# A change to a kernel

A Trainium2 kernel in raw Bass. Each change is traced through the code before it is run; then its result is given, and at the end why.

## The inputs

From the reference program:

~~~python
kernel_name = 'mk_vit_tower_cls_d1_tok_img768_r4_fcd72c'
~~~

The reference program's inputs, by name, type and shape:

~~~text
x: float32 [4, 3, 512, 192]
cls_tok: float32 [1, 1, 192]
L0_tok_freq_bands: float32 [6]
L0_tok_W: float32 [192, 6912]
L0_attn_w_qkv: float32 [192, 768]
L0_attn_temp: float32 [12, 1]
L0_attn_w_out: float32 [768, 192]
L0_attn_b_out: float32 [192]
L0_ffn_gate_w: float32 [8, 192]
L0_ffn_shared_gate: float32 [2, 768, 192]
L0_ffn_shared_up: float32 [2, 768, 192]
L0_ffn_shared_down: float32 [2, 192, 768]
L0_ffn_routed_gate: float32 [8, 768, 192]
L0_ffn_routed_up: float32 [8, 768, 192]
L0_ffn_routed_down: float32 [8, 192, 768]
~~~

## The kernel

This version passes the check below. Parts that the changes do not touch are left out, as marked.

~~~python
from contextlib import ExitStack, contextmanager
import numpy as np
# ... lines 3 to 8 stand in the diff
ACT = mybir.ActivationFunctionType
AX_X = mybir.AxisListType.X
B, SEQ, D = 4, 512, 192
P = 128
NX = B * SEQ
NT = NX // P + 1
CLS = NT - 1
T = NX + B
TPB = SEQ // P
KH = D // 2
BANDS = 6
VALS = 3 * D
XB = VALS // P
LEFT = VALS - XB * P
STEPS = XB * BANDS + BANDS // 2
HALF = NX // 2
HT_ = HALF // P
NH, DH = 12, 64
INNER = NH * DH
CH = INNER // P
HPC = P // DH
# ... lines 30 to 40 stand in the diff
    def __call__(self, ins):
        ins.then_inc(self.sem, 1)
# ... lines 43 to 45 left out
    def loop(self, trips, links):
        before = self.loops
        with self.eng.Fori(0, trips) as i:
            self.loops = before + i * links
            first = self.count
            yield i
# ... lines 52 to 71 stand in the diff
        tri, o = at("tri", [P, P], o)
        stats, o = at("stats", [P, NT, 6], o)
        mean_var, o = at("mean_var", [P, NT, 2], o)
        std, o = at("std", [P, NT], o)
        rstd, o = at("rstd", [P, NT], o)
        gate_sb, o = at("gate_sb", [KH, 2, NE], o)
# ... lines 78 to 95 stand in the diff
        slot, o = at("slot", [P, 2, NT], o, I32)
        tiles_i, o = at("tiles_i", [P, NE], o, I32)
        tiles_f, o = at("tiles_f", [P, 3, NE], o)
        expert_f, o = at("expert_f", [1, SLOT_TILES], o)
# ... lines 100 to 107 stand in the diff
        feat = []
        for r in range(RING):
            t_, o = at(f"feat{r}", [P, 2, HALF], o)
            feat.append(t_)
        turns, o = at("turns", [P, HALF], o, I32)
        phase = []
        for r in range(RING):
            t_, o = at(f"phase{r}", [P, 2, HALF], o)
            phase.append(t_)
        freq_sb, o = at("freq_sb", [P, BANDS + BANDS // 2], o)
        w_qkv_sb, o = at("w_qkv_sb", [KH, 2, INNER], o)
        w_out_sb, o = at("w_out_sb", [P, CH, D], o)
        heads_sb, o = at("heads_sb", [P, CH, NH], o)
# ... lines 121 to 126 stand in the diff
        w_sq, o = at("w_sq", [P, 2, CH, SEQ + 1], o)
        wp, o = at("wp", [P, CH, SEQ + 1], o)
        scratch, o = at("scratch", [P, SEQ], o)
        w_out_b, o = at("w_out_b", [P, CH, D], o)
# ... lines 131 to 135 left out
        soft, o = at("soft", [NH, 4], o)
        dots, o = at("dots", [P, CH], o)
# ... lines 138 to 166 stand in the diff
        assert o <= xn_at
        o = experts_at
        sh_silu1, o = at("sh_silu1", [P, 2, SEQ], o)
        sh_h1, o = at("sh_h1", [P, 2, SEQ], o)
        gat, o = at("gat", [P, 2, NT, D], o)
        ps = ctx.enter_context(nc.psum_tensor("ps", [P, 8, 512], F32))
        def sem(name):
            return ctx.enter_context(nc.semaphore(name))
        s_const = sem("constants_loaded")
        s_x = [sem(f"x_{name}_loaded") for name in ("first_block", "half0", "half1")]
        s_wtok = [sem(f"w_tok_{name}_loaded") for name in ("first", "rest")]
# ... lines 178 to 193 left out
        s_xnt = sem("normalised_columns_ready")
# ... lines 195 to 202 left out
        s_pb = sem("pi_spread")
        s_pbe = sem("pi_spread_used")
# ... lines 205 to 210 stand in the diff
        s_mask = sem("mask_ready")
        s_cnt = sem("counts_ready")
        s_slot = sem("slots_ready")
# ... lines 214 to 220 stand in the diff
        s_dn = sem("shared_hidden_used")
        s_ya = sem("shared_out_added")
# ... lines 223 to 225 left out
        s_xte = sem("slot_columns_ready")
        s_rg = sem("routed_gate_up_ready")
        s_rs = sem("routed_silu_ready")
        s_rh = sem("routed_hidden_ready")
# ... lines 230 to 237 left out
        def tile_rows(t):
            return P if t < CLS else B
        def columns(t):
            return slice(t * P, t * P + tile_rows(t))
        def tiles_of(group, last):
            own = [group * TPB + t for t in range(TPB)]
            return own + [CLS] if group == (B - 1 if last else 0) else own
        def order(n, group):
            return group * TPB + (group > 0 and n == 0)
        def bank(n, group, j):
# ... lines 248 to 253 stand in the diff
                for c in blocks:
                    if c < XB:
                        sp.dma_start(x_sb[:, c, cols], x_t[c * P:(c + 1) * P, cols]).then_inc(done, 16)
                    else:
                        for part in range(P // LEFT):
                            sp.dma_start(x_sb[part * LEFT:(part + 1) * LEFT, XB, cols], x_t[XB * P:, cols]).then_inc(done, 16)
            sp.dma_start(freq_sb[:], freqs).then_inc(s_freq, 16)
# ... lines 261 to 263 left out
            sp.dma_start(ident[:], c_ident).then_inc(s_const, 16)
            sp.dma_start(h_res[0:B, CLS, :], cls4).then_inc(s_cls, 16)
            sp.dma_start(tri[:], c_tri).then_inc(s_const, 16)
            sp.dma_start(gate_sb[:], gate_t).then_inc(s_const, 16)
            sp.dma_start(iota_sb[:], c_iota).then_inc(s_const, 16)
            sp.dma_start(valid_sb[:], c_valid).then_inc(s_const, 16)
            sp.dma_start(w_qkv_sb[:], w_qkv).then_inc(s_attnw, 16)
            sp.dma_start(w_out_sb[:], w_out).then_inc(s_attnw, 16)
            sp.dma_start(heads_sb[:], c_heads).then_inc(s_attnw, 16)
            sp.dma_start(spread_sb[:], c_spread).then_inc(s_attnw, 16)
            sp.dma_start(temp_sb[:], temp).then_inc(s_attnw, 16)
            sp.dma_start(bias_sb[:], b_out).then_inc(s_attnw, 16)
            sp.wait_ge(s_zero, 1)
# ... lines 277 to 293 stand in the diff
                    sp.wait_ge(s_xt, 2 * i + n + 1)
                    sp.dma_start(sx[:, n], slots_x[bass.ds((2 * i + 2 + n) * P, P), :]).then_inc(s_sxe[n], 16)
            for b in range(B):
                sp.wait_ge(s_ya, (B + 2) + b + 1)
                sp.dma_start(out[b, 1:, :].rearrange("(t p) d -> p t d", p=P), h_res[:, b * TPB:(b + 1) * TPB, :]).then_inc(s_out, 16)
            sp.wait_ge(s_ya, 2 * (B + 1) + 1)
            sp.dma_start(out[:, 0, :], h_res[0:B, CLS, :]).then_inc(s_out, 16)
            sp.wait_ge(s_out, 16 * (B + 1))
        @block.gpsimd
        def _(pool):
            nc.gpsimd.memset(zeros[:], 0.0).then_inc(s_zero, 1)
            pool.wait_ge(s_attnw, 16 * 6)
            for g in range(B):
                pool.wait_ge(s_xn, g + 1)
# ... lines 308 to 313 stand in the diff
                r = tile_rows(t)
                for j in range(2):
# ... lines 316 to 321 stand in the diff
            for t in range(NT):
                r = tile_rows(t)
                for j in range(2):
                    nc.gpsimd.indirect_dma_start(
                        gat[0:r, j, t, :], None, slots_y,
                        bass.IndirectOffsetOnAxis(ap=slot[0:r, j, t:t + 1], axis=0)).then_inc(s_gat[t // TPB], 16)
        @block.scalar
        def _(act):
# ... lines 330 to 335 left out
            def sines(step, r):
                act.wait_ge(s_turns, 2 * step + 2)
# ... lines 338 to 343 stand in the diff
                ins = nc.scalar.activation(std[:, first:first + TPB], mean_var[:, first:first + TPB, 1], ACT.Sqrt, bias=eps_sb[:])
                if CLS in own:
                    ins = nc.scalar.activation(std[0:B, CLS:CLS + 1], mean_var[0:B, CLS, 1:2], ACT.Sqrt, bias=eps_sb[0:B])
                ins.then_inc(s_std, 1)
            def norm_columns(n, group):
# ... lines 349 to 355 stand in the diff
                    nc.scalar.copy(w_sb[:, bass.ds(b % 2, 1), c, 0:SEQ], ps[:, c % 2:c % 2 + 1, :])
                    nc.scalar.activation(w_sq[:, bass.ds(b % 2, 1), c, 0:SEQ], ps[:, c % 2:c % 2 + 1, :], ACT.Square,
                                         accum_out=norm_sq[:, c:c + 1]).then_inc(s_qe, 1)
                act.wait_ge(s_q, b * (CH + 1) + CH + 1)
                nc.scalar.copy(w_sb[:, bass.ds(b % 2, 1), :, SEQ], ps[:, 2:3, 0:CH])
                nc.scalar.activation(w_sq[:, bass.ds(b % 2, 1), :, SEQ], ps[:, 2:3, 0:CH], ACT.Square).then_inc(s_qe, 1)
            def exponentials(b):
                act.wait_ge(s_mx, b + 1)
                nc.scalar.activation(pi[:, 0:SEQ + 1], lg[:], ACT.Exp, bias=soft[:, 0:1], accum_out=soft[:, 1:2]).then_inc(s_exp, 1)
            for half in range(2):
                for k in range(BANDS):
                    sines(half * STEPS + k, k % RING)
                if half:
                    deviations(0, 0)
                    deviations(0, 1)
# ... lines 371 to 376 stand in the diff
                for j in range(HT_):
                    nc.scalar.copy(h_res[:, half * HT_ + j, :], ps[:, j, 0:D]).then_inc(s_hrow, 1)
# ... lines 379 to 384 stand in the diff
            norm_columns(0, 3)
            with act.Fori(0, B - 1) as b:
# ... lines 387 to 389 left out
            for g in range(B):
                deviations(1, g)
                if g >= 1:
# ... lines 393 to 411 stand in the diff
            def store(j, n):
                act.wait_ge(s_rye, j + 2)
                act.dma_start(slots_y[bass.ds(j * P, P), :], sy[:, n]).then_inc(s_rst[n], 16)
            silu(0, 0)
# ... lines 416 to 428 left out
        def _(dve):
# ... lines 430 to 432 left out
            nc.vector.memset(ones[:], 1.0).then_inc(s_used, RING)
            nc.vector.memset(std[:], 1.0).then_inc(s_feat, 2 * RING)
            nc.vector.memset(rstd[:], 1.0).then_inc(s_ye, 1)
            nc.vector.memset(score[:], 0.0).then_inc(s_ya, 1)
            nc.vector.memset(top[:], 0.0).then_inc(s_rye, 1)
            nc.vector.memset(logit[:], 0.0).then_inc(s_dn, 2)
# ... lines 439 to 449 left out
            def deviation_inputs(n, group):
# ... lines 451 to 457 left out
                for t in own:
                    r = tile_rows(t)
                    last = nc.vector.bn_aggr(mean_var[0:r, t], stats[0:r, t])
                last.then_inc(s_var, 1)
            def normalise(n, group):
                own = tiles_of(group, n == 1)
# ... lines 464 to 468 left out
                for t in own:
                    r = tile_rows(t)
                    last = nc.vector.tensor_scalar(xn[0:r, t], h_res[0:r, t, :], mean_var[0:r, t, 0:1], rstd[0:r, t:t + 1],
                                                   ALU.subtract, ALU.mult)
                last.then_inc(s_xn, 1)
            for half in range(2):
                cols = slice(half * HALF, (half + 1) * HALF)
                dve.wait_ge(s_x[2 * half], 16 if half == 0 else 16 * (XB + 2))
# ... lines 477 to 483 left out
                else:
                    dve.wait_ge(s_x[1], 16 * (XB + 1))
                with link.loop(XB - 1, BANDS) as i:
                    for k in range(BANDS):
                        phases(half * STEPS + (i + 1) * BANDS + k, k % RING, x_sb[:, bass.ds(i + 1, 1), cols].rearrange("p a n -> p (a n)"), k)
                if half:
                    dve.wait_ge(s_zeroed, 16 * (SLOT_TILES // 4))
                    normalise(0, 0)
# ... lines 492 to 502 stand in the diff
                link(nc.vector.tensor_tensor(norm_sq[:], norm_sq[:], w_sq[:, bass.ds(b % 2, 1), :, SEQ].rearrange("p a c -> p (a c)"), ALU.add))
                link(nc.vector.tensor_scalar(norm_sq[:], norm_sq[:], 1e-24, None, ALU.max))
                link(nc.vector.reciprocal(inv_sq[:], norm_sq[:]))
                nc.vector.tensor_tensor(norm_lhs[:], heads_sb[:], inv_sq[:].rearrange("p (c a) -> p c a", a=1).to_broadcast([P, CH, NH]),
                                        ALU.mult).then_inc(s_nl, 1)
            def attend(b):
# ... lines 509 to 512 left out
                nc.vector.tensor_reduce(soft[:, 0:1], lg[:], AX_X, ALU.max, negate=True).then_inc(s_mx, 1)
# ... lines 514 to 518 left out
                nc.vector.reciprocal(pi[:, SEQ + 1:SEQ + 2], soft[:, 3:4]).then_inc(s_pi, 1)
                for c in range(CH):
                    dve.wait_ge(s_pb, b * CH + c + 1)
                    link(nc.vector.tensor_tensor(wp[:, c, 0:SEQ], ps[:, 6 + c % 2, :], w[:, c, 0:SEQ], ALU.mult))
                    nc.vector.scalar_tensor_tensor(out=scratch[:], in0=wp[:, c, 0:SEQ], scalar=1.0, in1=w[:, c, 0:SEQ],
                                                   op0=ALU.mult, op1=ALU.mult, accum_out=dots[:, c:c + 1]).then_inc(s_pbe, 1)
# ... lines 525 to 534 left out
                nc.vector.tensor_tensor(w_out_b[:], w_out_sb[:], neg_attn[:].rearrange("p (c a) -> p c a", a=1).to_broadcast([P, CH, D]),
                                        ALU.mult).then_inc(s_wo, 1)
            def attended(b):
                dve.wait_ge(s_y, b + 1)
                for t in range(TPB):
                    last = nc.vector.tensor_tensor(h_res[:, bass.ds(b * TPB + t, 1), :], y_tile(t).rearrange("p (a d) -> p a d", a=1),
                                                   h_res[:, bass.ds(b * TPB + t, 1), :], ALU.add)
                last.then_inc(s_ye, 1)
                dve.wait_ge(s_ye, b + 2)
                for t in range(TPB):
                    last = nc.vector.bn_stats(stats[:, bass.ds(b * TPB + t, 1)].rearrange("p a s -> p (a s)"),
# ... lines 546 to 558 left out
            nc.vector.tensor_tensor(h_res[0:B, CLS, :], ps[0:B, 0, 0:D], h_res[0:B, CLS, :], ALU.add).then_inc(s_ye, 1)
            dve.wait_ge(s_ye, B + 2)
# ... lines 561 to 567 stand in the diff
            link(nc.vector.tensor_reduce(row[:, 0], lg_ps, AX_X, ALU.max))
            nc.vector.tensor_tensor(logit[:], lg_ps, over_experts(row[:, 0]), ALU.subtract).then_inc(s_rm, 1)
            dve.wait_ge(s_re, 1)
            link(nc.vector.tensor_reduce(row[:, 1], score[:], AX_X, ALU.add))
            link(nc.vector.reciprocal(row[:, 2], row[:, 1]))
            link(nc.vector.tensor_tensor(score[:], score[:], over_experts(row[:, 2]), ALU.mult))
            def best_scores():
                for t in range(NT):
                    last = nc.vector.max(top[:, t], score[:, t])
                link(last)
            def best_experts():
                for t in range(NT):
                    last = nc.vector.max_index(top_at[:, t], top[:, t], score[:, t])
                link(last)
                link(nc.vector.tensor_copy(top_f[:], top_at[:]))
            def picks():
# ... lines 584 to 587 left out
                nc.vector.tensor_tensor(mask[:], pick[0][:], pick[1][:], ALU.add).then_inc(s_mask, 1)
# ... lines 589 to 591 left out
                for j in range(2):
                    last = nc.vector.tensor_tensor(weight[:, j], top[:, :, j], row[:, 0], ALU.mult)
                link(last)
            def places():
# ... lines 596 to 599 left out
                for e in range(NE):
                    last = nc.vector.tensor_tensor_scan(total[:, :, e], ones[:, 0:NT], place[:, :, e], 0.0, ALU.mult, ALU.add)
# ... lines 602 to 609 left out
            def slots():
# ... lines 611 to 616 left out
                link(nc.vector.tensor_tensor(before[:], tiles_f[0:1, 1:2].to_broadcast([1, SLOT_TILES, NE]),
                                             iota_sb[0:1, 0:SLOT_TILES].rearrange("p (t a) -> p t a", a=1).to_broadcast([1, SLOT_TILES, NE]), ALU.is_le))
                link(nc.vector.tensor_reduce(expert_f[:], before[:], AX_X, ALU.add))
                nc.vector.tensor_scalar(expert_i[:], expert_f[:], float(NE - 1), None, ALU.min).then_inc(s_te, 1)
# ... lines 621 to 628 stand in the diff
                    if own == 1:
                        h, y = h_res[0:B, CLS, :], y_tile(0, B)
                    else:
                        h, y = h_res[:, bass.ds(b * TPB + t, 1), :], y_tile(t).rearrange("p (a d) -> p a d", a=1)
                    last = nc.vector.scalar_tensor_tensor(out=h, in0=y, scalar=1.0 / NS, in1=h, op0=ALU.mult, op1=ALU.add)
                last.then_inc(s_ya, 1)
            for c in range(FC):
# ... lines 636 to 641 left out
                    picks()
                if c == 4:
# ... lines 644 to 664 stand in the diff
            slot_columns(0, 0)
            slot_columns(1, 1)
# ... lines 667 to 682 left out
            for b in range(B + 1):
                own = [b * TPB + t for t in range(TPB)] if b < B else [CLS]
                n = SEQ if b < B else B
                for c in range(FC):
                    hidden_chunk(B + 1 + b, c, n, sh_silu1, sh_h1)
                    if c == 2:
                        dve.wait_ge(s_gat[b], 16 * 2 * len(own))
                    if c in (2, 4):
                        for t in own:
                            r, j = tile_rows(t), c // 2 - 1
                            last = nc.vector.scalar_tensor_tensor(out=h_res[0:r, t], in0=gat[0:r, j, t], scalar=weight[0:r, j, t:t + 1],
# ... lines 694 to 697 left out
        def _(pe):
# ... lines 699 to 732 left out
            def project(b, chunks):
                for c in chunks:
                    if c >= 2:
                        pe.wait_ge(s_qe, b * (CH + 1) + c - 1)
                    for k in range(2):
                        ins = mm(ps[:, c % 2, :], w_qkv_sb[:, k, c * P:(c + 1) * P], xn_t[:, k, bass.ds(b * SEQ, SEQ)],
                                 start=k == 0, stop=k == 1)
                    ins.then_inc(s_q, 1)
            def project_class(b):
                for c in range(CH):
                    for k in range(2):
                        ins = mm(ps[:, 2, c:c + 1], w_qkv_sb[:, k, c * P:(c + 1) * P], xn_t[:, k, bass.ds(b + NX, 1)],
                                 start=k == 0, stop=k == 1)
                ins.then_inc(s_q, 1)
            def logits(b):
# ... lines 748 to 751 left out
                for c in range(CH):
                    ins = mm(ps[0:NH, 2, 32:33], norm_lhs[:, c], w_sq[:, half_, c, SEQ:SEQ + 1], start=c == 0, stop=c == CH - 1)
                ins.then_inc(s_lg, 1)
            def spread_pi(b):
                pe.wait_ge(s_pi, b + 1)
                for c in range(CH):
# ... lines 758 to 760 left out
                    mm(ps[:, 6 + c % 2, :], spread_sb[:, c], pi[:, 0:SEQ], start=True, stop=True).then_inc(s_pb, 1)
            def attention_out(b):
                pe.wait_ge(s_wo, 2 * b + 2)
                pe.wait_ge(s_ye, b + 1)
                for c in range(CH):
                    for t in range(TPB):
                        ins = mm(y_tile(t), wp[:, c, t * P:(t + 1) * P], w_out_b[:, c], start=c == 0 and t % 2 == 0, stop=c == CH - 1,
                                 skip_group_check=True)
                ins.then_inc(s_y, 1)
# ... lines 770 to 777 stand in the diff
            project_class(0)
            transposed_tokens(0, 2)
            transposed_tokens(0, 3)
            pe.wait_ge(s_xnt, NT)
# ... lines 782 to 793 left out
            for c in range(CH):
                ins = mm(ps[0:B, 0, 0:D], wp_cls[:, c], w_out_sb[:, c], start=c == 0, stop=c == CH - 1)
            ins.then_inc(s_y, 1)
            def router_logits(group):
                own = tiles_of(group, True)
                pe.wait_ge(s_xnt, NT + order(1, group) + len(own))
# ... lines 800 to 807 stand in the diff
            for g in range(1, B):
                transposed_tokens(1, g)
                router_logits(g - 1)
            router_logits(B - 1)
            def shared_gate_up(nth, c, s, tok, n):
# ... lines 813 to 821 stand in the diff
                if c == 0:
                    pe.wait_ge(s_ya, nth + 1)
                for t in range(-(-n // P)):
                    r = min(P, n - t * P)
                    ins = mm(y_tile(t, r), hidden[:, c % 2, t * P:t * P + r], sh_dn_sb[s][:, c], start=c == 0 and t % 2 == 0, stop=c == FC - 1,
                             skip_group_check=True)
                ins.then_inc(s_dn, 1)
            def shared_block(nth, s, tok, n, hidden):
                shared_gate_up(nth, 0, s, tok, n)
                for c in range(1, FC):
# ... lines 832 to 840 stand in the diff
                if c == 4:
                    pe.wait_ge(s_mask, 1)
                    masks = mask[:].rearrange("p t e -> p (t e)")
                    mm(ps[:, 6, 0:NT * NE], tri[:], masks, start=True, stop=True)
                    mm(ps[:, 7, 0:NT * NE], ones[:], masks, start=True, stop=True).then_inc(s_cnt, 1)
            shared_down(0, FC - 1, 0, SEQ, sh_h)
            with pe.Fori(1, B) as b:
                pe.wait_ge(s_h, b * FC)
                shared_block(b, 0, bass.ds(b * SEQ, SEQ), SEQ, sh_h)
            pe.wait_ge(s_h, B * FC)
# ... lines 851 to 858 stand in the diff
            def slot_transposes(n, loads):
                pe.wait_ge(s_sxe[n], 16 * loads)
                for k in range(2):
                    ins = nc.tensor.transpose(ps[0:KH, 3 * n, k * P:(k + 1) * P], sx[:, n, k * KH:(k + 1) * KH], ident[:])
                ins.then_inc(s_xt, 1)
# ... lines 864 to 871 stand in the diff
                pe.wait_ge(s_rye, j + 1)
                for c in range(FC):
                    ins = nc.tensor.transpose(ps[:, 6 + c // 4, (c % 4) * P:(c % 4 + 1) * P], hid[:, n, c * P:(c + 1) * P], ident[:])
                ins.then_inc(s_ht, 1)
            def down(j, n, e):
                pe.wait_ge(s_hte, j + 1)
                for c in range(FC):
# ... lines 879 to 885 stand in the diff
                if loads is not None:
                    slot_transposes(1 - n, loads)
# ... lines 888 to 894 stand in the diff
                e = [expert_of(2 * i + n) for n in range(3)]
                for n in range(2):
                    routed(2 * i + 1 + n, 1 - n, e[n + 1], e[n], i + 2)
            last = SLOT_TILES - 1
            e = [expert_of(last - 1), expert_of(last)]
# ... lines 900 to 906 stand in the diff
            pe.wait_ge(s_h, (2 * B + 1) * FC)
            shared_block(2 * B + 1, 1, slice(NX, T), B, sh_h1)
def _layouts(i):
# ... lines 910 to 913 left out
    def gate_up(g, u):
        both = np.concatenate([g, u], axis=1)
        return both.transpose(0, 2, 1).reshape(len(g), 2, KH, 2 * FF).transpose(0, 2, 1, 3)
# ... lines 917 to 920 left out
    return {
        "x_t": i["x"].reshape(NX, VALS).T,
        "freqs": np.concatenate([np.tile(f, (P, 1)), np.repeat(f.reshape(BANDS // 2, 2), LEFT, axis=1).T], axis=1),
        "w_tok": np.concatenate([full, left], axis=1),
        "cls4": np.tile(i["cls_tok"].reshape(1, D), (B, 1)),
        "w_qkv": i["L0_attn_w_qkv"].reshape(2, KH, INNER).transpose(1, 0, 2),
        "temp": i["L0_attn_temp"],
# ... lines 928 to 936 stand in the diff
        "c_heads": heads.reshape(CH, P, NH).transpose(1, 0, 2),
        "c_spread": heads.T.reshape(NH, CH, P),
        "c_iota": np.tile(np.concatenate([np.arange(SLOT_TILES), np.arange(NE)]).astype(np.float32), (P, 1)),
        "c_valid": (np.arange(P)[:, None] < np.where(np.arange(NT) < CLS, P, B)).astype(np.float32),
# ... lines 941 to 953 left out
~~~

## The check

Each version is built for the chip and then run in the instruction-level simulator with its race detector on. The run must end, and the outputs must be finite and agree with the reference within bounds. A version can fail by a data race, a semaphore race, a deadlock, NaN or inf, wrong values, a read of memory that it has not written, or a refusal by the build. The simulator fills memory that was never written with NaN and refuses most reads of bytes that still belong to an earlier tile.

## Change 1, to the kernel above

~~~diff
--- before.py
+++ after.py
@@ -3,6 +3,7 @@
 import concourse.bass as bass
 from concourse import mybir
 F32 = mybir.dt.float32
+F16 = mybir.dt.float16
 I32 = mybir.dt.int32
 U32 = mybir.dt.uint32
 ALU = mybir.AluOpType
@@ -30,11 +31,17 @@
 NE, NS = 8, 2
 FF = 768
 FC = FF // P
-EW = 2 * 2 * FF + FC * D
 SLOT_TILES = (2 * T - NE) // P + NE
 SLOTS = SLOT_TILES * P
 EPS = 1e-5
 RING = 3
+PIECE = 512
+GU_PIECES = 2 * 2 * FF // PIECE
+GU = 2 * 2 * FF
+X_UP = 4096.0
+NORM_PIECES = 2 * (XB - 1) * BANDS
+NORM = (NS + NE) * KH * GU // P // NORM_PIECES
+COLS = 6
 class Chain:
     def __init__(self, eng, sem):
         self.eng, self.sem, self.count, self.loops = eng, sem, 0, 0
@@ -52,20 +59,21 @@
             assert self.count == first + links, (self.count - first, links)
         self.loops = before
         self.count += links * (trips - 1)
-def vit_tower(nc, x_t, freqs, w_tok, cls4, w_qkv, temp, w_out, b_out, gate_t, sh_gu, sh_dn, ex_gu, ex_dn,
+def vit_tower(nc, x_t, freqs, w_tok, cls4, w_qkv, temp, w_out, b_out, gate_t, gu, sh_dn, ex_dn,
               c_ident, c_tri, c_heads, c_spread, c_iota, c_valid, out, slots_x, slots_y):
     ctx = ExitStack()
     base = -(-nc.sbuf_base // 32) * 32
     limit = nc.sbuf_base + nc.sbuf_bytes_remaining
     used = {}
     def at(name, shape, offset, dt=F32):
-        size = -(-int(np.prod(shape[1:])) * 4 // 32) * 32
+        size = -(-int(np.prod(shape[1:])) * (2 if dt == F16 else 4) // 32) * 32
         used[name] = nc.alloc_sbuf_tensor_at(name, shape, dt, offset=offset)
         assert offset + size <= limit, (name, offset + size, limit)
         return used[name], offset + size
     with ctx:
         o = base
         h_res, o = at("h_res", [P, NT, D], o)
+        x16, _ = at("x16", [KH, 2, 2, T], o, F16)
         xn_t, o = at("xn_t", [KH, 2, T], o)
         ident, o = at("ident", [P, P], o)
         ones, o = at("ones", [P, P], o)
@@ -78,18 +86,18 @@
         iota_sb, o = at("iota_sb", [P, SLOT_TILES + NE], o)
         valid_sb, o = at("valid_sb", [P, NT], o)
         before, _ = at("before", [1, SLOT_TILES, NE], o)
+        place, _ = at("place", [P, NT, NE], o)
         logit, o = at("logit", [P, NT, NE], o)
+        mask, _ = at("mask", [P, NT, NE], o)
         score, o = at("score", [P, NT, NE], o)
         top, o = at("top", [P, NT, 8], o)
+        total, _ = at("total", [P, NT, NE], o)
         top_at, o = at("top_at", [P, NT, 8], o, U32)
         top_f, o = at("top_f", [P, NT, 8], o)
         pick = []
         for j in range(2):
             t_, o = at(f"pick{j}", [P, NT, NE], o)
             pick.append(t_)
-        mask, o = at("mask", [P, NT, NE], o)
-        place, o = at("place", [P, NT, NE], o)
-        total, o = at("total", [P, NT, NE], o)
         row, o = at("row", [P, 4, NT], o)
         weight, o = at("weight", [P, 2, NT], o)
         slot_f, o = at("slot_f", [P, NT], o)
@@ -100,8 +108,13 @@
         expert_i, o = at("expert_i", [1, SLOT_TILES], o, I32)
         half_pi, o = at("half_pi", [P, 1], o)
         eps_sb, o = at("eps_sb", [P, 1], o)
+        peak, o = at("peak", [P, 2], o)
+        root, o = at("root", [P, 1], o)
+        w_up, o = at("w_up", [P, 1], o)
+        gu_down, o = at("gu_down", [P, 1], o)
         experts_at = o
-        rest_at = experts_at + NE * EW * 4
+        down_at = experts_at + (NE * GU + PIECE) * 4
+        rest_at = down_at + NE * FC * D * 4
         o = experts_at
         x_sb, o = at("x_sb", [P, XB + 1, NX], o)
         w_tok_sb, o = at("w_tok_sb", [P, STEPS, 2, D], o)
@@ -121,6 +134,8 @@
         spread_sb, o = at("spread_sb", [NH, CH, P], o)
         temp_sb, o = at("temp_sb", [NH, 1], o)
         bias_sb, o = at("bias_sb", [P, D], o)
+        stage, o = at("stage", [P, 2, NORM], o)
+        weight_norms, o = at("weight_norms", [P, NORM_PIECES], o)
         assert o <= limit - NT * D * 4
         o = experts_at
         w_sb, o = at("w_sb", [P, 2, CH, SEQ + 1], o)
@@ -138,29 +153,33 @@
         cls_dots, o = at("cls_dots", [P, CH], o)
         neg_attn, o = at("neg_attn", [P, CH], o)
         wp_cls, o = at("wp_cls", [P, CH, B], o)
-        ex_gu_sb = nc.alloc_sbuf_tensor_at("ex_gu_sb", [KH, NE, 2, 2 * FF], F32, offset=experts_at)
-        ex_dn_sb, o = at("ex_dn_sb", [P, NE, FC, D], experts_at + NE * 2 * 2 * FF * 4)
+        ex16 = nc.alloc_sbuf_tensor_at("ex16", [KH, NE * GU_PIECES * 2 * PIECE], F16, offset=experts_at)
+        ex_raw = nc.alloc_sbuf_tensor_at("ex_raw", [KH, NE, 2, 2 * FF], F32, offset=experts_at + PIECE * 4)
+        ex_dn_sb, o = at("ex_dn_sb", [P, NE, FC, D], down_at)
         assert o == rest_at
         xn_at = (limit - NT * D * 4) // 32 * 32
         xn, _ = at("xn", [P, NT, D], xn_at)
         zeros, _ = at("zeros", [P, 4, D], xn_at)
-        sh_at = rest_at
-        sh_gu_sb = [nc.alloc_sbuf_tensor_at("sh_gu0", [KH, 2, 2 * FF], F32, offset=sh_at), None]
-        sh_dn0, o = at("sh_dn0", [P, FC, D], sh_at + 2 * 2 * FF * 4)
+        sh_dn_sb, sh16, sh_raw = [], [], []
+        for i in range(NS):
+            t_, o = at(f"sh_dn{i}", [P, FC, D], rest_at)
+            sh_dn_sb.append(t_)
+            sh_raw.append(at(f"sh_raw{i}", [KH, 2, 2 * FF], o + PIECE * 4)[0])
+            t_, o = at(f"sh16_{i}", [KH, GU_PIECES, 2, PIECE], o, F16)
+            sh16.append(t_)
+        shared_end = o
+        cols_sb, _ = at("cols", [KH, COLS, 2, P], shared_end + PIECE * 4)
         sh_silu, o = at("sh_silu", [P, 2, SEQ], o)
         sh_h, o = at("sh_h", [P, 2, SEQ], o)
         assert o <= xn_at
         o = xn_at
         sx, o = at("sx", [P, 2, D], o)
         sx_t = [None, None]
-        sx_t[0], o = at("sx_t0", [KH, 2, P], o)
-        sx_t[1], o = at("sx_t1", [KH, 2, P], o)
+        sx_t[0], o = at("sx_t0", [KH, 2, 2, P], o, F16)
+        sx_t[1], o = at("sx_t1", [KH, 2, 2, P], o, F16)
         hid, o = at("hid", [P, 2, FF], o)
         sy, o = at("sy", [P, 2, D], o)
-        o = rest_at
-        sh_gu_sb[1], o = at("sh_gu1", [KH, 2, 2 * FF], o)
-        sh_dn1, o = at("sh_dn1", [P, FC, D], o)
-        sh_dn_sb = [sh_dn0, sh_dn1]
+        o = shared_end + PIECE * 4
         hid_t = [None, None]
         hid_t[0], o = at("hid_t0", [P, FC, P], o)
         hid_t[1], o = at("hid_t1", [P, FC, P], o)
@@ -205,6 +224,14 @@
         s_wo = sem("scaled_w_out_ready")
         s_y = sem("attention_out_ready")
         s_ye = sem("attention_out_added")
+        s_stage = [sem(f"weights_staged{i}") for i in range(2)]
+        s_norm = sem("weight_norms_taken")
+        s_peak = sem("weight_peak_ready")
+        s_peakt = sem("weight_peak_moved")
+        s_root = sem("weight_root_ready")
+        s_xl = sem("low_columns_ready")
+        s_split = [sem(f"shared{i}_weights_split") for i in range(NS)]
+        s_exsplit = sem("expert_weights_split")
         s_rl = sem("router_logits_ready")
         s_rm = sem("router_maximum_taken")
         s_re = sem("router_exp_ready")
@@ -214,7 +241,8 @@
         s_te = sem("tile_experts_ready")
         s_scat = sem("rows_scattered")
         s_shw = [sem(f"shared{i}_weights_loaded") for i in range(2)]
-        s_exw = sem("expert_weights_loaded")
+        s_exw = sem("expert_gate_up_loaded")
+        s_exd = sem("expert_down_loaded")
         s_gu = sem("shared_gate_up_ready")
         s_silu = sem("shared_silu_ready")
         s_h = sem("shared_hidden_ready")
@@ -248,6 +276,10 @@
             return 4 + (order(n, group) + j) % 4
         def y_tile(t, r=P):
             return ps[0:r, 4 + t // 2, (t % 2) * D:(t % 2 + 1) * D]
+        def high_part(high, raw):
+            return nc.vector.tensor_scalar(high, raw, w_up[0:KH], None, ALU.mult)
+        def low_part(low, high, raw):
+            return nc.vector.scalar_tensor_tensor(out=low, in0=raw, scalar=w_up[0:KH], in1=high, op0=ALU.mult, op1=ALU.subtract)
         @block.sync
         def _(sp):
             def load_x(blocks, cols, done):
@@ -277,17 +309,25 @@
             zero_rows = slots_x.rearrange("(n a p) d -> n p a d", p=P, a=4)
             for n in range(SLOT_TILES // 4):
                 sp.dma_start(zero_rows[n], zeros[:]).then_inc(s_zeroed, 16)
+            gu_flat = gu.rearrange("e k a n -> (e k a n)").rearrange("(p n) -> p n", p=P)
+            for n in range(2):
+                sp.dma_start(stage[:, n], gu_flat[:, n * NORM:(n + 1) * NORM]).then_inc(s_stage[n], 16)
+            with sp.Fori(1, NORM_PIECES // 2) as i:
+                for n in range(2):
+                    sp.wait_ge(s_norm, 2 * i + n - 1)
+                    sp.dma_start(stage[:, n], gu_flat[:, bass.ds((2 * i + n) * NORM, NORM)]).then_inc(s_stage[n], 16)
             sp.wait_ge(s_ye, B + 2)
-            sp.dma_start(sh_gu_sb[0][:], sh_gu[0]).then_inc(s_shw[0], 16)
+            sp.dma_start(sh_raw[0][:], gu[0]).then_inc(s_shw[0], 16)
             sp.dma_start(sh_dn_sb[0][:], sh_dn[0]).then_inc(s_shw[0], 16)
             for e in range(NE):
-                sp.dma_start(ex_gu_sb[:, e], ex_gu[e]).then_inc(s_exw, 16)
-                sp.dma_start(ex_dn_sb[:, e], ex_dn[e]).then_inc(s_exw, 16)
+                sp.dma_start(ex_raw[:, e], gu[NS + e]).then_inc(s_exw, 16)
+            for e in range(NE):
+                sp.dma_start(ex_dn_sb[:, e], ex_dn[e]).then_inc(s_exd, 16)
             sp.wait_ge(s_scat, 16 * 2 * NT)
             for n in range(2):
                 sp.dma_start(sx[:, n], slots_x[n * P:(n + 1) * P, :]).then_inc(s_sxe[n], 16)
             sp.wait_ge(s_ya, B + 2)
-            sp.dma_start(sh_gu_sb[1][:], sh_gu[1]).then_inc(s_shw[1], 16)
+            sp.dma_start(sh_raw[1][:], gu[1]).then_inc(s_shw[1], 16)
             sp.dma_start(sh_dn_sb[1][:], sh_dn[1]).then_inc(s_shw[1], 16)
             with sp.Fori(0, SLOT_TILES // 2 - 1) as i:
                 for n in range(2):
@@ -308,6 +348,12 @@
                 for t in tiles_of(g, False):
                     r = tile_rows(t)
                     nc.gpsimd.tensor_tensor(h_res[0:r, t], h_res[0:r, t], bias_sb[0:r, :], ALU.add).then_inc(s_hb, 1)
+            for g in range(B):
+                for j, t in enumerate(tiles_of(g, True)):
+                    at_, r = order(1, g) + j, tile_rows(t)
+                    pool.wait_ge(s_xnt, NT + at_ + 1)
+                    nc.gpsimd.tensor_tensor(x16[:, 1, :, columns(t)], cols_sb[:, at_ % COLS, :, 0:r], x16[:, 0, :, columns(t)],
+                                            ALU.subtract).then_inc(s_xl, 1)
             pool.wait_ge(s_slot, 2)
             pool.wait_ge(s_zeroed, 16 * (SLOT_TILES // 4))
             for t in range(NT):
@@ -316,6 +362,16 @@
                     nc.gpsimd.indirect_dma_start(
                         slots_x, bass.IndirectOffsetOnAxis(ap=slot[0:r, j, t:t + 1], axis=0),
                         xn[0:r, t, :], None).then_inc(s_scat, 16)
+            pool.wait_ge(s_shw[1], 32)
+            flat_raw = sh_raw[1][:].rearrange("p k n -> p (k n)")
+            for p in range(GU_PIECES):
+                raw, (high, low) = flat_raw[:, p * PIECE:(p + 1) * PIECE], (sh16[1][:, p, 0], sh16[1][:, p, 1])
+                nc.gpsimd.tensor_scalar(raw, raw, w_up[0:KH], None, ALU.mult).then_inc(s_split[1], 1)
+                pool.wait_ge(s_split[1], 3 * p + 1)
+                nc.gpsimd.tensor_copy(high, raw).then_inc(s_split[1], 1)
+                pool.wait_ge(s_split[1], 3 * p + 2)
+                nc.gpsimd.tensor_tensor(low, raw, high, ALU.subtract).then_inc(s_split[1], 1)
+                pool.wait_ge(s_split[1], 3 * p + 3)
             for n in range(2):
                 pool.wait_ge(s_rst[n], 16 * (SLOT_TILES // 2))
             pool.wait_ge(s_ry, SLOT_TILES)
@@ -338,6 +394,10 @@
                 act.wait_ge(s_used, step + 1)
                 nc.scalar.activation(feat[r][:, 0], phase[r][:, 0], ACT.Sin, scale=6.283185).then_inc(s_feat, 1)
                 nc.scalar.activation(feat[r][:, 1], phase[r][:, 1], ACT.Sin, bias=half_pi[:], scale=-6.283185).then_inc(s_feat, 1)
+            def norm_piece(c, k, half):
+                piece = half * (XB - 1) * BANDS + (c - 1) * BANDS + k
+                act.wait_ge(s_stage[k % 2], 16 * (half * (XB - 1) * BANDS // 2 + (c - 1) * (BANDS // 2) + k // 2 + 1))
+                nc.scalar.activation(stage[:, k % 2], stage[:, k % 2], ACT.Square, accum_out=weight_norms[:, bass.ds(piece, 1)]).then_inc(s_norm, 1)
             def deviations(n, group):
                 act.wait_ge(s_var, n * B + group + 1)
                 first, own = group * TPB, tiles_of(group, n == 1)
@@ -349,7 +409,16 @@
                 for j, t in enumerate(tiles_of(group, n == 1)):
                     r = tile_rows(t)
                     act.wait_ge(s_xnp, n * NT + order(n, group) + j + 1)
-                    nc.scalar.copy(xn_t[:, :, columns(t)], ps[0:KH, bank(n, group, j), 0:2 * r].rearrange("p (k n) -> p k n", k=2)).then_inc(s_xnt, 1)
+                    moved = ps[0:KH, bank(n, group, j), 0:2 * r].rearrange("p (k n) -> p k n", k=2)
+                    if n == 0:
+                        nc.scalar.copy(xn_t[:, :, columns(t)], moved).then_inc(s_xnt, 1)
+                        continue
+                    at_ = order(n, group) + j
+                    if at_ >= COLS:
+                        act.wait_ge(s_xl, at_ - COLS + 1)
+                        act.wait_ge(s_rl, at_ - COLS + 1)
+                    nc.scalar.mul(cols_sb[:, at_ % COLS, :, 0:r], moved, X_UP)
+                    nc.scalar.mul(x16[:, 0, :, columns(t)], moved, X_UP).then_inc(s_xnt, 1)
             def attention_columns(b):
                 for c in range(CH):
                     act.wait_ge(s_q, b * (CH + 1) + c + 1)
@@ -371,6 +440,7 @@
                 with act.Fori(1, XB) as c:
                     for k in range(BANDS):
                         sines(half * STEPS + c * BANDS + k, k % RING)
+                        norm_piece(c, k, half)
                 for k in range(BANDS // 2):
                     sines(half * STEPS + XB * BANDS + k, k % RING)
                 act.wait_ge(s_used, half * STEPS + STEPS + RING)
@@ -379,6 +449,8 @@
             deviations(0, 2)
             norm_columns(0, 0)
             deviations(0, 3)
+            act.wait_ge(s_peakt, 2)
+            nc.scalar.activation(root[:], ps[:, 3, P:P + 1], ACT.Sqrt).then_inc(s_root, 1)
             norm_columns(0, 1)
             attention_columns(0)
             norm_columns(0, 2)
@@ -393,19 +465,20 @@
                     norm_columns(1, g - 1)
             norm_columns(1, B - 1)
             act.wait_ge(s_rm, 1)
-            nc.scalar.activation(score[:], logit[:], ACT.Exp).then_inc(s_re, 1)
+            nc.scalar.activation(score[:], logit[:], ACT.Exp, scale=1.0 / X_UP).then_inc(s_re, 1)
             def shared(s, silu):
                 def block_(first, n):
                     for c in range(FC):
                         act.wait_ge(s_gu, first + c + 1)
-                        nc.scalar.activation(silu[:, c % 2, 0:n], ps[:, 2 * (c % 2), 0:n], ACT.Silu).then_inc(s_silu, 1)
+                        nc.scalar.activation(silu[:, c % 2, 0:n], ps[:, 2 * (c % 2), 0:n], ACT.Silu, scale=gu_down[:]).then_inc(s_silu, 1)
                 with act.Fori(0, B) as b:
                     block_((s * (B + 1) + b) * FC, SEQ)
                 block_((s * (B + 1) + B) * FC, B)
             shared(0, sh_silu)
             def silu(j, n):
                 act.wait_ge(s_rg, j + 1)
-                nc.scalar.activation(hid[:, n, :], ps[:, 3 * n:3 * n + 3, :].rearrange("p a n -> p (a n)")[:, 0:FF], ACT.Silu).then_inc(s_rs, 1)
+                nc.scalar.activation(hid[:, n, :], ps[:, 3 * n:3 * n + 3, :].rearrange("p a n -> p (a n)")[:, 0:FF], ACT.Silu,
+                                     scale=gu_down[:]).then_inc(s_rs, 1)
             def hidden_columns(j, n):
                 act.wait_ge(s_ht, j + 1)
                 nc.scalar.copy(hid_t[n][:], ps[:, 6:8, :].rearrange("p a n -> p (a n)")[:, 0:FF].rearrange("p (c n) -> p c n", c=FC)).then_inc(s_hte, 1)
@@ -492,11 +565,21 @@
                     normalise(0, 1)
                 for k in range(BANDS // 2):
                     phases(half * STEPS + XB * BANDS + k, k % RING, x_sb[:, XB, cols], BANDS + k)
+            dve.wait_ge(s_norm, NORM_PIECES)
+            nc.vector.tensor_reduce(peak[:, 0:1], weight_norms[:], AX_X, ALU.max).then_inc(s_peak, 1)
             dve.wait_ge(s_hrow, CLS)
             deviation_inputs(0, 2)
+            dve.wait_ge(s_peakt, 1)
+            link(nc.vector.tensor_reduce(peak[0:1, 1:2], ps[0:1, 3, 0:P], AX_X, ALU.max))
+            nc.vector.tensor_scalar(peak[0:1, 1:2], peak[0:1, 1:2], 1e-30, None, ALU.max).then_inc(s_peak, 1)
             deviation_inputs(0, 3)
             normalise(0, 2)
             normalise(0, 3)
+            dve.wait_ge(s_root, 1)
+            link(nc.vector.tensor_scalar(root[:].bitcast(I32), root[:].bitcast(I32), 0x7F800000, None, ALU.bitwise_and))
+            link(nc.vector.tensor_scalar(gu_down[:], root[:], 2.0 ** -14 / X_UP, None, ALU.mult))
+            link(nc.vector.reciprocal(w_up[:], root[:]))
+            link(nc.vector.tensor_scalar(w_up[:], w_up[:], 2.0 ** 14, None, ALU.mult))
             dve.wait_ge(s_attnw, 16 * 6)
             def norms(b):
                 dve.wait_ge(s_qe, b * (CH + 1) + CH + 1)
@@ -561,7 +644,16 @@
             deviation_inputs(1, B - 1)
             for g in range(B):
                 normalise(1, g)
-            dve.wait_ge(s_rl, 1)
+            dve.wait_ge(s_shw[0], 32)
+            flat_raw = sh_raw[0][:].rearrange("p k n -> p (k n)")
+            for p in range(GU_PIECES):
+                raw, (high, low) = flat_raw[:, p * PIECE:(p + 1) * PIECE], (sh16[0][:, p, 0], sh16[0][:, p, 1])
+                link(high_part(high, raw))
+                last = low_part(low, high, raw)
+                if p < GU_PIECES - 1:
+                    link(last)
+            last.then_inc(s_split[0], 1)
+            dve.wait_ge(s_rl, NT)
             lg_ps = ps[:, 3, 0:NT * NE].rearrange("p (t e) -> p t e", e=NE)
             def over_experts(x):
                 return x.rearrange("p (t a) -> p t a", a=1).to_broadcast([P, NT, NE])
@@ -621,8 +713,8 @@
             def hidden_chunk(nth, c, n, silu, hidden):
                 dve.wait_ge(s_silu, nth * FC + c + 1)
                 dve.wait_ge(s_dn, nth * FC + c + 1)
-                nc.vector.tensor_tensor(hidden[:, c % 2, 0:n], silu[:, c % 2, 0:n], ps[:, 2 * (c % 2) + 1, 0:n],
-                                        ALU.mult).then_inc(s_h, 1)
+                nc.vector.scalar_tensor_tensor(out=hidden[:, c % 2, 0:n], in0=ps[:, 2 * (c % 2) + 1, 0:n], scalar=gu_down[:],
+                                               in1=silu[:, c % 2, 0:n], op0=ALU.mult, op1=ALU.mult).then_inc(s_h, 1)
             def shared_out(nth, b, own):
                 dve.wait_ge(s_dn, nth * FC + FC + 2)
                 for t in range(own):
@@ -644,21 +736,39 @@
                     places()
             shared_out(0, 0, TPB)
             slots()
-            with dve.Fori(1, B) as b:
+            raw_flat = ex_raw[:].rearrange("p e k n -> p (e k n)")
+            per_block = NE * GU_PIECES // (B - 1)
+            dve.wait_ge(s_exw, 16 * NE)
+            with link.loop(B - 1, 2 * per_block - 1) as i:
                 for c in range(FC):
-                    hidden_chunk(b, c, SEQ, sh_silu, sh_h)
-                shared_out(b, b, TPB)
+                    hidden_chunk(i + 1, c, SEQ, sh_silu, sh_h)
+                    for p in range(c * per_block // FC, (c + 1) * per_block // FC):
+                        at_ = i * (per_block * PIECE) + p * PIECE
+                        raw = raw_flat[:, bass.ds(at_, PIECE)]
+                        high, low = ex16[:, bass.ds(at_ * 2, PIECE)], ex16[:, bass.ds(at_ * 2 + PIECE, PIECE)]
+                        link(high_part(high, raw))
+                        last = low_part(low, high, raw)
+                        if p < per_block - 1:
+                            link(last)
+                last.then_inc(s_exsplit, 1)
+                dve.wait_ge(s_exsplit, i + 1)
+                shared_out(i + 1, i + 1, TPB)
             for c in range(FC):
                 hidden_chunk(B, c, B, sh_silu, sh_h)
             shared_out(B, 0, 1)
             dve.wait_ge(s_scat, 16 * 2 * NT)
             def slot_columns(j, n):
                 dve.wait_ge(s_xt, j + 1)
-                nc.vector.tensor_copy(sx_t[n][:], ps[0:KH, 3 * n, 0:2 * P].rearrange("p (k n) -> p k n", k=2)).then_inc(s_xte, 1)
+                moved = ps[0:KH, 3 * n, 0:2 * P].rearrange("p (k n) -> p k n", k=2)
+                nc.vector.tensor_scalar(sx_t[n][:, 0], moved, X_UP, None, ALU.mult).then_inc(s_xte, 1)
+                dve.wait_ge(s_xte, 2 * j + 1)
+                nc.vector.scalar_tensor_tensor(out=sx_t[n][:, 1], in0=moved, scalar=X_UP, in1=sx_t[n][:, 0],
+                                               op0=ALU.mult, op1=ALU.subtract).then_inc(s_xte, 1)
             def routed_hidden(j, n):
                 dve.wait_ge(s_rs, j + 1)
                 up = ps[:, 3 * n:3 * n + 3, :].rearrange("p a n -> p (a n)")[:, FF:2 * FF]
-                nc.vector.tensor_tensor(hid[:, n], hid[:, n], up, ALU.mult).then_inc(s_rh, 1)
+                nc.vector.scalar_tensor_tensor(out=hid[:, n], in0=up, scalar=gu_down[:], in1=hid[:, n],
+                                               op0=ALU.mult, op1=ALU.mult).then_inc(s_rh, 1)
             def routed_out(j, n):
                 dve.wait_ge(s_ry, j + 1)
                 nc.vector.tensor_copy(sy[:, n], ps[:, 7, 256:256 + D]).then_inc(s_rye, 1)
@@ -770,8 +880,12 @@
             pe.wait_ge(s_const, 16 * 5)
             for j in range(4, HT_):
                 pe.wait_ge(s_hrow, HT_ + j + 1)
+            pe.wait_ge(s_peak, 1)
+            nc.tensor.transpose(ps[0:1, 3, 0:P], peak[:, 0:1], ident[:]).then_inc(s_peakt, 1)
             transposed_tokens(0, 0)
             transposed_tokens(0, 1)
+            pe.wait_ge(s_peak, 2)
+            mm(ps[:, 3, P:P + 1], ones[0:1], peak[0:1, 1:2], start=True, stop=True).then_inc(s_peakt, 1)
             pe.wait_ge(s_attnw, 16 * 6)
             pe.wait_ge(s_xnt, TPB + 1)
             project(0, range(CH))
@@ -800,8 +914,8 @@
                 for t in own:
                     r = tile_rows(t)
                     for k in range(2):
-                        ins = mm(ps[0:r, 3, t * NE:(t + 1) * NE], xn_t[:, k, columns(t)], gate_sb[:, k], start=k == 0, stop=k == 1)
-                if group == B - 1:
+                        ins = mm(ps[0:r, 3, t * NE:(t + 1) * NE], cols_sb[:, t % COLS, k, 0:r],
+                                 gate_sb[:, k], start=k == 0, stop=k == 1)
                     ins.then_inc(s_rl, 1)
             pe.wait_ge(s_ye, B + 2)
             transposed_tokens(1, 0)
@@ -813,9 +927,11 @@
                 if c >= 2:
                     pe.wait_ge(s_h, nth * FC + c - 1)
                 for u in range(2):
+                    piece, at_ = divmod(u * FF + c * P, PIECE)
                     for k in range(2):
-                        ins = mm(ps[:, 2 * (c % 2) + u, 0:n], sh_gu_sb[s][:, k, u * FF + c * P:u * FF + (c + 1) * P],
-                                 xn_t[:, k, tok], start=k == 0, stop=k == 1)
+                        for w, x in ((0, 0), (0, 1), (1, 0)):
+                            ins = mm(ps[:, 2 * (c % 2) + u, 0:n], sh16[s][:, k * (GU_PIECES // 2) + piece, w, at_:at_ + P],
+                                     x16[:, x, k, tok], start=k == w == x == 0, stop=k == w == 1)
                 ins.then_inc(s_gu, 1)
             def shared_down(nth, c, s, n, hidden):
                 pe.wait_ge(s_h, nth * FC + c + 1)
@@ -832,9 +948,10 @@
                     shared_gate_up(nth, c, s, tok, n)
                     shared_down(nth, c - 1, s, n, hidden)
                 shared_down(nth, FC - 1, s, n, hidden)
-            pe.wait_ge(s_shw[0], 32)
+            pe.wait_ge(s_split[0], 1)
+            pe.wait_ge(s_xl, NT)
+            shared_gate_up(0, 0, 0, slice(0, SEQ), SEQ)
             pe.wait_ge(s_rm, 1)
-            shared_gate_up(0, 0, 0, slice(0, SEQ), SEQ)
             for c in range(1, FC):
                 shared_gate_up(0, c, 0, slice(0, SEQ), SEQ)
                 shared_down(0, c - 1, 0, SEQ, sh_h)
@@ -851,8 +968,8 @@
             shared_block(B, 0, slice(NX, T), B, sh_h)
             pe.wait_ge(s_ya, B + 2)
             pe.wait_ge(s_te, 1)
-            pe.wait_ge(s_exw, 16 * 2 * NE)
-            gu_flat = ex_gu_sb[:].rearrange("p e k n -> p (e k n)")
+            pe.wait_ge(s_exd, 16 * NE)
+            pe.wait_ge(s_exsplit, B - 1)
             dn_flat = ex_dn_sb[:].rearrange("p e c d -> p (e c d)")
             def expert_of(j):
                 return pe.value_load(expert_i[0:1, bass.ds(j, 1)], min_val=0, max_val=NE - 1)
@@ -864,8 +981,10 @@
             def gate_up(n, e, parts):
                 for q in parts:
                     for k in range(2):
-                        ins = mm(ps[:, 3 * n + q, :], sx_t[n][:, k], gu_flat[:, bass.ds(e * (2 * 2 * FF) + (k * 2 * FF + q * 512), 512)],
-                                 start=k == 0, stop=k == 1)
+                        for x, w in ((0, 0), (0, 1), (1, 0)):
+                            at_ = ((k * (GU_PIECES // 2) + q) * 2 + w) * PIECE
+                            ins = mm(ps[:, 3 * n + q, :], sx_t[n][:, x, k], ex16[:, bass.ds(e * (2 * GU) + at_, PIECE)],
+                                     start=k == w == x == 0, stop=k == x == 1)
                 return ins
             def hidden_transposes(j, n):
                 pe.wait_ge(s_rh, j + 1)
@@ -879,7 +998,7 @@
                     ins = mm(ps[:, 7, 256:256 + D], hid_t[n][:, c], dn_flat[:, bass.ds(e * (FC * D) + c * D, D)], start=c == 0, stop=c == FC - 1)
                 ins.then_inc(s_ry, 1)
             def routed(j, n, e, e_before, loads):
-                pe.wait_ge(s_xte, j + 1)
+                pe.wait_ge(s_xte, 2 * j + 2)
                 gate_up(n, e, [0])
                 hidden_transposes(j - 1, 1 - n)
                 gate_up(n, e, [1, 2]).then_inc(s_rg, 1)
@@ -888,7 +1007,7 @@
                 down(j - 1, 1 - n, e_before)
             slot_transposes(0, 1)
             e = expert_of(0)
-            pe.wait_ge(s_xte, 1)
+            pe.wait_ge(s_xte, 2)
             gate_up(0, e, [0, 1, 2]).then_inc(s_rg, 1)
             slot_transposes(1, 1)
             with pe.Fori(0, SLOT_TILES // 2 - 1) as i:
@@ -900,7 +1019,7 @@
             routed(last, 1, e[1], e[0], None)
             hidden_transposes(last, 1)
             down(last, 1, e[1])
-            pe.wait_ge(s_shw[1], 32)
+            pe.wait_ge(s_split[1], 3 * GU_PIECES)
             with pe.Fori(0, B) as b:
                 pe.wait_ge(s_h, (B + 1 + b) * FC)
                 shared_block(B + 1 + b, 1, bass.ds(b * SEQ, SEQ), SEQ, sh_h1)
@@ -928,9 +1047,9 @@
         "w_out": i["L0_attn_w_out"].reshape(CH, P, D).transpose(1, 0, 2),
         "b_out": np.tile(i["L0_attn_b_out"], (P, 1)),
         "gate_t": i["L0_ffn_gate_w"].T.reshape(2, KH, NE).transpose(1, 0, 2),
-        "sh_gu": gate_up(i["L0_ffn_shared_gate"], i["L0_ffn_shared_up"]),
+        "gu": np.concatenate([gate_up(i["L0_ffn_shared_gate"], i["L0_ffn_shared_up"]),
+                              gate_up(i["L0_ffn_routed_gate"], i["L0_ffn_routed_up"])]),
         "sh_dn": down(i["L0_ffn_shared_down"]),
-        "ex_gu": gate_up(i["L0_ffn_routed_gate"], i["L0_ffn_routed_up"]),
         "ex_dn": down(i["L0_ffn_routed_down"]),
         "c_ident": np.eye(P, dtype=np.float32),
         "c_tri": np.triu(np.ones((P, P), np.float32), 1),
~~~

### Trace

1. Hunks in order.
   - Constants: `PIECE`=512, `GU_PIECES`=6, `GU`=3072, `NORM_PIECES`=36, `NORM`=640, `COLS`=6.
   - Space: `x16` over `xn_t`; `place`, `mask`, `total` over `logit`, `score`, `top`; four small tiles; `ex16`/`ex_raw`, `sh16`/`sh_raw`, `cols` and f16 `sx_t`; `stage`, `weight_norms`.
   - New semaphores `s_stage`, `s_norm`, `s_peak`, `s_peakt`, `s_root`, `s_xl`, `s_split`, `s_exsplit`, `s_exd`.
   - SP stages weights and loads raw ones. Pool makes low columns and splits shared 1.
   - ACT squares pieces, takes a root, writes scaled columns. DVE finds the scale, splits shared 0 and the experts, rescales products.
   - PE moves the peak through bank 3 and runs three f16 products per k.

2. Space. Offsets relative to `base`: `h_res` 13056 and `x16`/`xn_t` 16416 give 29472; through `valid_sb` 32128; `logit` to `pick1` adds 3808, to 35936; through `expert_i` 37088; the six single-value tiles give `experts_at` = 37280.
   - First phase: `x_sb` 40960, `w_tok_sb` 41472, `feat` 24576, `turns` 4096, `phase` 24576, `freq_sb` 64, weights through `bias_sb` 14912, so 187936. `stage` and `weight_norms` end at 193216.
   - Last phase: `down_at` = 37280+100352 = 137632, `rest_at` = 174496, `shared_end` = 191392, `sh_h` ends at 199584.
   - With 208 KiB usable, as the Trainium skill's SBUF page gives approximately, the last 13056 bytes begin at 199936. Margin is 352 bytes. The old end was 199040, so growth is 544. The exact `sbuf_base` is not printed, so a small doubt remains.

3. Staged norms. 10·96·3072 = 2949120 elements, /128 = 23040 = 36·640: exact. `norm_piece` with half=0, c=1, k=0 waits 16 on slot 0; half=1, c=2, k=3 is piece 27 and waits 16·(9+3+1+1)=16·14, where 27//2+1=14; the last is piece 35, waiting 16·18. SP reloads slot n for piece 2i+n after `s_norm` 2i+n-1, which is piece 2(i-1)+n squared. No two loads share a slot's semaphore in flight.

4. Can the peak path deadlock? DVE takes `s_norm` 36, increments `s_peak` to 1, does `deviation_inputs(0, 2)` and waits `s_peakt` 1. PE transposes into `ps[0:1, 3, 0:P]` after `s_hrow` 16, so bank 3 is evacuated. PE then runs `transposed_tokens(0, 0)` and `(0, 1)`; the columns of group 0 are drained by `norm_columns(0, 0)`, ahead of ACT's wait on `s_peakt` 2. DVE gives `s_peak` 2 before `deviation_inputs(0, 3)`, and ACT's `deviations(0, 3)` depends only on that. Then the `ones[0:1]` product lands, the root is taken, and DVE passes `s_root`. No cycle.

5. Bank 3. The DVE read of the row completes before `s_peak` 2, which PE awaits before its second write. ACT's read of column 128 precedes `attention_columns(0)`, and any attention logits of block 0 need `s_nl`, behind `s_qe` from ACT. Rows 12..127 of column 128, later read in `lg_ps`, hold the finite spread peak.

6. Scale. `root` is masked to its power of two, so |w|·`w_up` < 2·2^14 = 32768, inside f16. Normalised x is at most about 13.8, times 4096 is about 56600, also inside. `gu_down` undoes both. The mask is a bitwise operation on an I32 view, where the skill's DVE operand page says immediates are raw bits; 0x7F800000 is also exact as fp32. Every dependent operation is linked. The dropped low·low term is about 2^-22.

7. x16 over xn_t: 2·2·2052·2 = 16416 bytes, equal. Second-norm columns exist only after PE passed `s_ye` B+2, behind its last projection. Pool awaits `s_xnt` NT+at_+1; the preceding `cols_sb` write on ACT's FIFO carries no increment, but the later one does, and ACT is strict FIFO.

8. Ring of columns. Slot at_%6 is reused after `s_xl` and `s_rl` at_-5, exactly the count that covers tile at_-6. With n=1, order is group·4, so at_ equals t and PE's `t % COLS` matches. Tile 6 needs `s_rl` 1: PE does transposes of group 1, which need only tiles 0..3 drained, then logits of group 0. Tile 11 needs 6, given by logits of group 1. Tile 16's transpose shares a bank with tile 12, which needs `s_rl` 7, while 8 are out. Tile 14 needs 9, from group 2, issued after that transpose. No deadlock.

9. Router values are scaled by 4096, and the Exp carries `1.0 / X_UP`. DVE waits `s_rl` NT=17, met since the increment now sits in the tile loop.

10. Shared 0 split. Raw piece p sits at o+2048+2048p; its high and low go to o+2048p, over raw p-1, already consumed, with every link between. The final increment covers all. The tail reaches `shared_end`+2048, where `cols` starts: disjoint. `sh_silu` slot 0 is written after `s_gu`, which follows `s_split[0]`; slot 1 and `sh_h` overlie `cols`, and PE awaited `s_xl` NT after its own logits. Early `shared_gate_up(0, 0, ...)` touches banks 0 and 1, while DVE reads bank 3.

11. Index check: k=1, u=1, c=5 is 768+640=1408, piece 2, at 384; index 3+2. First flag only at k=w=x=0; the stop falls on the last of six. Routed: e·6144+((k·3+q)·2+w)·512 matches the layout 2·GU per expert.

12. Expert split. `per_block`=16, links per trip 2·16-1=31, and exactly the last low part is unlinked, closed by `s_exsplit` i+1. Trip 0 covers pieces 0..15, trip 2 pieces 32..47. `s_exw` 16·8 covers all raw loads before. PE waits `s_exsplit` 3 and `s_exd` 128.

13. Shared 1. SP loads after `s_ya` B+2=6: memset plus five outputs, so `sh16[0]` and `sh_silu` are dead. `hid_t` begins where `sh_raw[1]` ends. Pool counts three per piece, waiting after each; PE waits 18. Pool reads only SBUF.

14. `slot_columns`: two increments per j, inner wait 2j+1, PE 2j+2, so both PSUM reads finish before gate-up overwrites bank 3n. The products take one PSUM input each.

15. Router overlays. `mask` over `score`: `best_experts` links its last score read first. `total` over `top`: the weights link before `places()`. `before` (1280 bytes) now covers `place`, `mask` and part of `total`; it is written after lines 611-616, and PE's mask read is behind `s_cnt`. Printed later lines read only `before` and `expert_f`. The omitted lines in `picks` and `slots` cannot be checked.

16. Weighing: no printed line breaks an order, a count or a range. The riskiest new access is `cols` beneath `sh_silu` and `sh_h`, closed by `pe.wait_ge(s_xl, NT)`. Residual doubt lies in the 352-byte margin and the unseen router lines. The forecast is a pass.

Verdict before the run: it passes the check (chance of passing: 80 in 100).

### Result

The version passed the check.

## Why change 1 passed

A near version was refused by the build:

~~~text
ValueError: I-303: Engine Pool is invalid for TensorScalarPtr instruction. Must be DVE. A scalar_tensor_tensor runs only on the Vector engine (DVE), and the compiler refuses the program. Use nc.vector.scalar_tensor_tensor
  line 1063, in kernel: vit_tower(nc, **args)
  line 343, in vit_tower: @block.gpsimd
  line 356, in _: nc.gpsimd.scalar_tensor_tensor(out=x16[:, 1, :, columns(t)], in0=cols_sb[:, at_ % COLS, :, 0:r], scalar=X_UP,
~~~

From that version to this one (the hunks that bear on the fault; 7 others are left out):

~~~diff
--- before.py
+++ after.py
@@ -278,8 +277,8 @@
         def y_tile(t, r=P):
             return ps[0:r, 4 + t // 2, (t % 2) * D:(t % 2 + 1) * D]
-        def split_piece(engine, high, low, raw):
-            rounded = engine.tensor_scalar(high, raw, w_up[0:KH], None, ALU.mult)
-            return rounded, lambda: engine.scalar_tensor_tensor(out=low, in0=raw, scalar=w_up[0:KH], in1=high,
-                                                                op0=ALU.mult, op1=ALU.subtract)
+        def high_part(high, raw):
+            return nc.vector.tensor_scalar(high, raw, w_up[0:KH], None, ALU.mult)
+        def low_part(low, high, raw):
+            return nc.vector.scalar_tensor_tensor(out=low, in0=raw, scalar=w_up[0:KH], in1=high, op0=ALU.mult, op1=ALU.subtract)
         @block.sync
         def _(sp):
@@ -354,6 +353,6 @@
                     at_, r = order(1, g) + j, tile_rows(t)
                     pool.wait_ge(s_xnt, NT + at_ + 1)
-                    nc.gpsimd.scalar_tensor_tensor(out=x16[:, 1, :, columns(t)], in0=cols_sb[:, at_ % COLS, :, 0:r], scalar=X_UP,
-                                                   in1=x16[:, 0, :, columns(t)], op0=ALU.mult, op1=ALU.subtract).then_inc(s_xl, 1)
+                    nc.gpsimd.tensor_tensor(x16[:, 1, :, columns(t)], cols_sb[:, at_ % COLS, :, 0:r], x16[:, 0, :, columns(t)],
+                                            ALU.subtract).then_inc(s_xl, 1)
             pool.wait_ge(s_slot, 2)
             pool.wait_ge(s_zeroed, 16 * (SLOT_TILES // 4))
@@ -367,8 +366,11 @@
             flat_raw = sh_raw[1][:].rearrange("p k n -> p (k n)")
             for p in range(GU_PIECES):
-                rounded, rest = split_piece(nc.gpsimd, sh16[1][:, p, 0], sh16[1][:, p, 1], flat_raw[:, p * PIECE:(p + 1) * PIECE])
-                rounded.then_inc(s_split[1], 1)
-                pool.wait_ge(s_split[1], 2 * p + 1)
-                rest().then_inc(s_split[1], 1)
+                raw, (high, low) = flat_raw[:, p * PIECE:(p + 1) * PIECE], (sh16[1][:, p, 0], sh16[1][:, p, 1])
+                nc.gpsimd.tensor_scalar(raw, raw, w_up[0:KH], None, ALU.mult).then_inc(s_split[1], 1)
+                pool.wait_ge(s_split[1], 3 * p + 1)
+                nc.gpsimd.tensor_copy(high, raw).then_inc(s_split[1], 1)
+                pool.wait_ge(s_split[1], 3 * p + 2)
+                nc.gpsimd.tensor_tensor(low, raw, high, ALU.subtract).then_inc(s_split[1], 1)
+                pool.wait_ge(s_split[1], 3 * p + 3)
             for n in range(2):
                 pool.wait_ge(s_rst[n], 16 * (SLOT_TILES // 2))
@@ -416,5 +418,5 @@
                         act.wait_ge(s_xl, at_ - COLS + 1)
                         act.wait_ge(s_rl, at_ - COLS + 1)
-                    nc.scalar.copy(cols_sb[:, at_ % COLS, :, 0:r], moved)
+                    nc.scalar.mul(cols_sb[:, at_ % COLS, :, 0:r], moved, X_UP)
                     nc.scalar.mul(x16[:, 0, :, columns(t)], moved, X_UP).then_inc(s_xnt, 1)
             def attention_columns(b):
@@ -464,5 +466,5 @@
             norm_columns(1, B - 1)
             act.wait_ge(s_rm, 1)
-            nc.scalar.activation(score[:], logit[:], ACT.Exp).then_inc(s_re, 1)
+            nc.scalar.activation(score[:], logit[:], ACT.Exp, scale=1.0 / X_UP).then_inc(s_re, 1)
             def shared(s, silu):
                 def block_(first, n):
@@ -1013,5 +1020,5 @@
             hidden_transposes(last, 1)
             down(last, 1, e[1])
-            pe.wait_ge(s_split[1], 2 * GU_PIECES)
+            pe.wait_ge(s_split[1], 3 * GU_PIECES)
             with pe.Fori(0, B) as b:
                 pe.wait_ge(s_h, (B + 1 + b) * FC)
~~~

The change is easiest to break on Pool, which now makes the low half of every normalised column and splits the second shared expert. The near version did both with `scalar_tensor_tensor`; the build refused it at the `x16[:, 1, :, columns(t)]` instruction. The message states the rule: that operation runs only on DVE.

The passing version gives ACT the multiplication: `nc.scalar.mul(cols_sb[:, at_ % COLS, :, 0:r], moved, X_UP)`. Pool then needs only `nc.gpsimd.tensor_tensor(..., ALU.subtract)`. Logits thus come out 4096 times larger, and `scale=1.0 / X_UP` in the Exp undoes that.

The shared split becomes `tensor_scalar`, `tensor_copy` and `tensor_tensor`, three increments per piece. Each is followed by a wait, and PE waits `3 * GU_PIECES` = 18. The old `split_piece(nc.gpsimd, ...)` would likely have met the same refusal next (not run). The remaining `scalar_tensor_tensor` calls, `low_part` among them, are on `nc.vector`.



Elsewhere the printed waits and byte ranges hold on recount.

On a chip. No chip run of this version is shown, and a pass in the simulator leaves that open.

The trace in hindsight. The forecast was right. Steps 1 and 15 misplace one overlay: `total` is allocated just before `top_at`, so it lies over `top_at`, not over `top`. The 1280 bytes of `before` therefore cover `place`, `mask` and the first 192 bytes of `top`, not part of `total`. Nothing printed breaks by this, since the last printed read of `top_at` is the linked copy into `top_f`. Step 2 calls `peak` a single-value tile; it holds two, and its 32 bytes are counted rightly. Recounted: the space ends of 193216 and 199584, the 36 pieces of 640, the ring wait of at_-5, 31 links per trip, and 18 for the second shared split all agree.

Steps 7 and 13 carry the Pool work, and they settle its order and counts. They do not ask whether Pool may run each operation, which is the point on which the near version fell. Step 5 speaks of column 128 only, although `lg_ps` runs to column 135.

The 352-byte margin rests on an approximate limit, and step 15 on left-out router lines. The pass settles the margin for this build, and in the simulator the router overlays too.

To carry over. When elementwise work is moved to Pool, check that each operation is allowed on that engine: here `scalar_tensor_tensor` had to become operations Pool accepts. Then recount the waits and follow any scale moved to another engine to where it is undone.
